# A change to a kernel

A Trainium2 kernel in raw Bass. Each change is traced through the code before it is run; then its result is given, and at the end why.

## The inputs

From the reference program:

~~~python
kernel_name = 'mk_conv_preact_d1_conv_nchw256_r4_735293'
_drawn_inputs = setup_inputs
def setup_inputs(seed: int=0):
    np.random.seed(seed)
    _w = jnp.asarray
    def _rec_inputs():
        import jax
        import jax.numpy as jnp
        _gk = jax.random.key(seed)
        x = -0.0002091 + 1 * jax.random.normal(jax.random.fold_in(_gk, 1), (32, 64, 56, 56), jnp.float32)
        return x
    x = _rec_inputs()
    def _L0_conv_setup():
        import jax, jax.numpy as jnp
        import numpy as np
        B, CIN, COUT, H, W, K, KH, KW = (32, 64, 64, 56, 56, 4, 3, 3)
        STRIDE, PAD = ((1, 1), [(1, 1), (1, 1)])
        key = jax.random.key(seed)
        ks = jax.random.split(key, 8)
        s_w = 1.0 / np.sqrt(CIN * KH * KW)
        return {'x': jax.random.normal(ks[0], (B, CIN, H, W), jnp.float32), 'weight': jax.random.normal(ks[1], (K, COUT, CIN, KH, KW), jnp.float32) * s_w, 'bias': jax.random.normal(ks[2], (K, COUT), jnp.float32) * s_w, 'fc1_w': jax.random.normal(ks[3], (K, CIN), jnp.float32) / np.sqrt(CIN), 'fc1_b': jax.random.normal(ks[4], (K,), jnp.float32) * 0.01, 'fc2_w': jax.random.normal(ks[5], (K, K), jnp.float32) / np.sqrt(K), 'fc2_b': jax.random.normal(ks[6], (K,), jnp.float32) * 0.01}
    _L0_conv_all = _L0_conv_setup()
    _L0_conv_in = {k: v for k, v in _L0_conv_all.items() if k in ('weight', 'bias', 'fc1_w', 'fc1_b', 'fc2_w', 'fc2_b')}
    del _L0_conv_all
    return {'x': x, 'L0_conv_weight': _L0_conv_in['weight'], 'L0_conv_bias': _L0_conv_in['bias'], 'L0_conv_fc1_w': _L0_conv_in['fc1_w'], 'L0_conv_fc1_b': _L0_conv_in['fc1_b'], 'L0_conv_fc2_w': _L0_conv_in['fc2_w'], 'L0_conv_fc2_b': _L0_conv_in['fc2_b']}
def setup_inputs(seed=0):
    import zlib
    import numpy as np
    out = dict(_drawn_inputs(seed))
    spreads = {}
    factors = {'L0_conv_bias': 3.014,
     'L0_conv_fc1_w': 8.0,
     'L0_conv_fc1_b': 8.0,
     'L0_conv_fc2_w': 8.0,
     'L0_conv_fc2_b': 8.0}
    for name, (base, spread) in spreads.items():
        noise = np.random.default_rng([zlib.crc32(name.encode()), seed]).standard_normal(out[name].shape)
        drawn = base * np.exp(spread * noise) if base else spread * noise
        out[name] = jnp.asarray(drawn.astype(out[name].dtype))
    for name, factor in factors.items():
        out[name] = (out[name] * factor).astype(out[name].dtype)
    return out
~~~

## The kernel

This version passes the check below. Parts that the changes do not touch are left out, as marked.

~~~python
import concourse.bass as bass
from concourse import mybir
from concourse.alu_op_type import AluOpType as ALU
from contextlib import ExitStack
B, C, H, W, K, TAPS = 32, 64, 56, 56, 4, 9
PAIRS = B // 2
P = 2 * C
PIX = H * W
CENTRE = 4
REGION = H // 2
ROWS = 7
GROUPS = REGION // ROWS
GN = ROWS * W
HALF = REGION * W
SLOTS = 3
SPLIT = HALF + 2 * GN + W
LAST_ROWS = (8, 8, 7, 5)
TAP_ORDERS = ((4, 3, 5, 0, 1, 2, 6, 7, 8), (4, 3, 5, 6, 7, 8, 0, 1, 2))
CHUNK = 448
CHUNKS = PIX // CHUNK
PIECES = ((0, 2), (2, 4), (4, 6), (6, 7))
PIECE_OF = (0, 0, 1, 1, 2, 2, 3)
GATE = 0
SUMMED = 2
XSCALE = 512.0
WLIMIT = 32768.0
EPS = 1e-5
ROOT_BITS = float(0x5F3759DF)
DOWN = 2.0 ** -40
FC1, BIAS, B1, FC2 = 0, K, 2 * K, 3 * K
SMALL = FC2 + K * (K + 1)
ONE, RANGE, WEIGHTS = K, K + 1, K + 2
SUMS = K + 2
TURNED = (2, 3, 0, 1)
X_RING = 4
WARM_PRODUCTS = (38, 8, 12, 5, 5, 4, 3)
EARLY = 4
GROUPED = 8
SUMS_AT = ((1, 2, 6), (1, 2, 2), (1, 2, 2), (1, 1, 8), (1, 0, 8), (1, 0, 1), (0, 2, 6), (0, 2, 4), (1, 0, 2))
SUMS_LATER = (1, 0, TAPS)
LED = 7
PART_ORDER = ((0, 0), (0, 1), (1, 0), (1, 1), (0, 2), (1, 2), (2, 0), (2, 1), (2, 2))
PARTS = tuple(slice(3 * row * C, 3 * (row + 1) * C) for row in (1, 0, 2))
def band(p, g, r):
    rows = LAST_ROWS if p == PAIRS - 1 else GROUPS * (ROWS,)
    at = sum(rows[:g])
    if r == 0:
        row = rows[-1] + at if g < GROUPS - 1 else 0
    else:
        row = REGION + at
    return row, rows[g], at * W
def mixed(p):
    return len(PARTS) * min(p + 1, EARLY) + (1 + p + 1 - EARLY if p >= EARLY else 0)
def mixtures(p):
    return len(PARTS) * min(p + 1, EARLY) + max(0, p + 1 - EARLY)
def shares(p, n=0):
    return n * K - max(0, n - 2) if p == 0 else K * (mixtures(p - 1) + n) - 1
def lows(p):
    return p + len(PARTS)
def dynamic_conv(nc, x, w_t, small, out):
    fp32, fp16 = mybir.dt.float32, mybir.dt.float16
    ACT, AX = mybir.ActivationFunctionType, mybir.AxisListType
    x_d = x.rearrange("(p i) c h w -> p (i c) (h w)", i=2)
    out_d = out.rearrange("(p i) c h w -> p (i c) (h w)", i=2)
    ctx = ExitStack()
    with ctx:
        def sb(name, shape, dt=fp32):
            return ctx.enter_context(nc.sbuf_tensor(name, shape, dt))
        def ps(name):
            return ctx.enter_context(nc.psum_tensor(name, [P, 512], fp32))
        def sem(name):
            return ctx.enter_context(nc.semaphore(name))
        x_sb = [sb(f"x{i}", [P, PIX]) for i in range(X_RING)]
        xh = [sb(f"xh{i}", [P, PIX], fp16) for i in range(2)]
        xl = [sb(f"xl{i}", [P, PIX], fp16) for i in range(2)]
        o_sb = [[sb(f"o{i}{r}", [P, HALF]) for r in range(2)] for i in range(2)]
        w_sb = sb("w_sb", [P, K, TAPS * C])
        mix = sb("mix", [P, TAPS * C])
        wh = [sb(f"wh{i}", [P, TAPS * C], fp16) for i in range(2)]
        wl = [sb(f"wl{i}", [P, TAPS * C], fp16) for i in range(2)]
        small_sb = sb("small_sb", [P, SMALL])
        ones = sb("ones", [P, P])
        scale = sb("scale", [P, P])
        eye = sb("eye", [P, C])
        eye_std = sb("eye_std", [P, C])
        half_power = sb("half_power", [P, 1])
        minus_half = sb("minus_half", [P, 1])
        b1_part = sb("b1_part", [P, K])
# ... lines 89 to 97 left out
        total = sb("total", [P, 1])
# ... lines 99 to 108 left out
        rstd = sb("rstd", [P, 1])
        fdiff = sb("fdiff", [P, K])
        sums = sb("sums", [P, SUMS])
# ... lines 112 to 114 left out
        ex = sb("ex", [P, K])
        exsum = sb("exsum", [P, 1])
        stdx = sb("stdx", [P, 1])
# ... lines 118 to 122 left out
        std = [sb(f"std{i}", [P, 1]) for i in range(2)]
# ... lines 124 to 128 left out
        acc = [[ps(f"acc{t}{r}") for r in range(2)] for t in range(SLOTS)]
        tiny = [ps(f"tiny{m}") for m in range(2)]
        s_small = sem("s_small")
        s_weights = [sem(f"s_weights{n}") for n in range(2)]
        s_range = sem("s_range")
# ... lines 134 to 138 left out
        s_summed = sem("s_summed")
        s_own = sem("s_own")
        s_mv = sem("s_mv")
        s_root = sem("s_root")
        s_first_std = sem("s_first_std")
        s_eye = sem("s_eye")
        s_const = sem("s_const")
        s_warm = sem("s_warm")
        s_wsquares = sem("s_wsquares")
        s_wnorms = sem("s_wnorms")
        x_piece = [sem(f"x_piece{n}") for n in range(len(PIECES))]
        x_in = [[sem(f"x_in{i}{n}") for n in range(2)] for i in range(X_RING)]
        dch = sem("dch")
# ... lines 152 to 156 left out
        s_sums = sem("s_sums")
        s_norm = sem("s_norm")
        s_fc1 = sem("s_fc1")
# ... lines 160 to 162 left out
        s_exp = sem("s_exp")
        s_part = sem("s_part")
        s_share = sem("s_share")
        s_bias = sem("s_bias")
        s_mix = sem("s_mix")
# ... lines 168 to 181 left out
        stored = [[sem(f"stored{i}{r}") for r in range(2)] for i in range(2)]
        def rows_of(t, half):
            return t[:, half * HALF:(half + 1) * HALF]
        halves = (slice(0, C), slice(C, P))
        last_pair = PAIRS - 1
        def high_inputs_made(engine, p, half):
            if p < EARLY:
                for n in (2 * half, 2 * half + 1):
                    engine.wait_ge(s_quarter[n], p + 1)
            else:
                engine.wait_ge(s_xh[half], p - EARLY + 1)
        def upper_rows(p, g):
            row, rows, at = band(p, g, 0)
            return out_d[p][:, row * W:(row + rows) * W], o_sb[p % 2][0][:, at:at + rows * W]
        def lower_rows(p, m, g):
            row, rows, at = band(p, g, 1)
            return out_d[p][halves[m], row * W:(row + rows) * W], o_sb[p % 2][1][halves[1 - m], at:at + rows * W]
        block = ctx.enter_context(nc.Block())
        @block.sync
        def _(sp):
            def load_quarter(p, n):
                if p >= X_RING:
                    for half in range(2):
                        sp.wait_ge(s_xl[half], p - X_RING + 1)
                pixels = slice(n * HALF // 2, (n + 1) * HALF // 2)
                sp.dma_start(x_sb[p % X_RING][:, pixels], x_d[p, :, pixels]).then_inc(x_in[p % X_RING][n % 2], 16)
            def quarter_landed(p, n):
                sp.wait_ge(x_in[p % X_RING][n % 2], 32 * (p // X_RING - (p % X_RING == 0)) + 16 * (n // 2 + 1))
            def cross_params(p):
                i = p % 2
                sp.wait_ge(s_par, p + 1)
                for m in range(2):
                    sp.dma_start(crossed[i][halves[1 - m], :], par[i][halves[m], :]).then_inc(s_outp[i], 16)
            def store_group(p, g):
                i, n = p % 2, GROUPS * p + g
                sp.wait_ge(s_res, 2 * n + 1)
                sp.dma_start(*upper_rows(p, g)).then_inc(stored[i][0], 16)
                sp.wait_ge(s_res, 2 * n + 2)
                for m in range(2):
                    sp.dma_start(*lower_rows(p, m, g)).then_inc(stored[i][1], 16)
            for n, (first, end) in enumerate(PIECES):
                pixels = slice(first * CHUNK, end * CHUNK)
                sp.dma_start(x_sb[0][:, pixels], x_d[0, :, pixels]).then_inc(x_piece[n], 16)
            for n, (piece, ks) in enumerate(((GATE, slice(0, 2)), (len(PIECES) - 1, slice(2, K)))):
                sp.wait_ge(x_piece[piece], 16)
                sp.dma_start(w_sb[:, ks, :], w_t[:, ks, :]).then_inc(s_weights[n], 16)
            sp.wait_ge(s_weights[0], 16)
            for n in range(4):
                load_quarter(1, n)
            cross_params(0)
            for p in range(2, X_RING):
                for n in range(4):
                    if n >= 2:
                        quarter_landed(p, n - 2)
                    else:
                        quarter_landed(p - 1, n + 2)
                    load_quarter(p, n)
            for p in range(PAIRS):
                for g in range(GROUPS if p < last_pair else GROUPS - 1):
                    store_group(p, g)
                    if g == 2 and p < last_pair:
                        cross_params(p + 1)
                    if p + X_RING < PAIRS and (p >= GROUPED or g == 2):
                        load_quarter(p + X_RING, 0 if p < GROUPED else g)
                if p < GROUPED:
                    for n in range(1, 4):
                        if n >= 2:
                            quarter_landed(p + X_RING, n - 2)
                        load_quarter(p + X_RING, n)
            i, g = last_pair % 2, GROUPS - 1
            sp.wait_ge(s_res, 2 * GROUPS * PAIRS - 1)
            sp.dma_start(*upper_rows(last_pair, g)).then_inc(stored[i][0], 16)
            sp.wait_ge(s_res_last, 1)
            sp.dma_start(*lower_rows(last_pair, 0, g)).then_inc(stored[i][1], 16)
            for i in range(2):
                for r in range(2):
                    sp.wait_ge(stored[i][r], 16 * (1 + r) * GROUPS * PAIRS // 2)
        summed = stats[:, 0, 6 * SUMMED:6 * (SUMMED + 1)].rearrange("p (h v) -> p h v", v=3)
        @block.gpsimd
        def _(pool):
            nc.gpsimd.memset(ones[:], 1.0)
            nc.gpsimd.memset(half_power[:], 0.5)
            nc.gpsimd.memset(minus_half[:], -0.5)
            nc.gpsimd.memset(summed[:, :, 0:1], CHUNK / 2).then_inc(s_counts, 1)
            nc.gpsimd.memset(scale[:], 1.0 / DOWN / WLIMIT)
            nc.gpsimd.memset(sums[:], 1.0 / C)
            nc.gpsimd.memset(eye[:], 0.0).then_inc(s_const, 1)
            pool.wait_ge(s_const, 1)
            nc.gpsimd.affine_select(out=eye[:], in_=eye[:], compare_op=ALU.not_equal, fill=1.0, base=0,
                                    pattern=[[-1, C]], channel_multiplier=1).then_inc(s_const, 1)
            pool.wait_ge(s_const, 2)
            nc.gpsimd.affine_select(out=eye[:], in_=eye[:], compare_op=ALU.not_equal, fill=1.0, base=-C,
                                    pattern=[[-1, C]], channel_multiplier=1).then_inc(s_const, 1)
            pool.wait_ge(s_small, 16)
            nc.gpsimd.tensor_scalar(b1_part[:], small_sb[:, B1:B1 + K], 1.0 / C, None,
                                    ALU.mult).then_inc(s_const, 1)
            pool.wait_ge(s_const, 4)
            def second_low_inputs(p):
                pool.wait_ge(s_xn[1], p + 1)
                high_inputs_made(pool, p, 1)
                pool.wait_ge(s_xl[0], p + 1)
                if p >= 2:
                    pool.wait_ge(s_conv, 2 * GROUPS * (p - 1))
                i = p % 2
                for start, end, done in ((HALF, SPLIT, s_xl_first), (SPLIT, PIX, s_xl[1])):
                    nc.gpsimd.tensor_tensor(xl[i][:, start:end], x_sb[p][:, start:end], xh[i][:, start:end],
                                            ALU.subtract).then_inc(done, 1)
            first_value = x_sb[0][:, SUMMED * CHUNK:SUMMED * CHUNK + 1]
            pool.wait_ge(s_counts, 1)
            pool.wait_ge(s_moments, 1)
            nc.gpsimd.tensor_scalar(moment_square[:], moments[:, 0:1], moments[:, 0:1], -0.5 / CHUNK, ALU.mult,
                                    ALU.mult).then_inc(s_square, 1)
            nc.gpsimd.tensor_scalar(summed[:, :, 1:2], moments[:, 0:1].unsqueeze(1).to_broadcast([P, 2, 1]), -1.0 / CHUNK,
                                    first_value, ALU.mult, ALU.add).then_inc(s_summed, 1)
            pool.wait_ge(s_square, 1)
            nc.gpsimd.tensor_scalar(moment_square[:], moment_square[:], 0.5 * EPS * PIX, None, ALU.add).then_inc(s_square, 1)
            pool.wait_ge(s_moments, 2)
            pool.wait_ge(s_square, 2)
            nc.gpsimd.tensor_scalar(summed[:, :, 2:3], moments[:, 1:2].unsqueeze(1).to_broadcast([P, 2, 1]), 0.5,
                                    moment_square[:], ALU.mult, ALU.add).then_inc(s_summed, 1)
            pool.wait_ge(s_mv, 1)
            nc.gpsimd.tensor_tensor(rstd[:], mv[:, 1:2], minus_half[:], ALU.pow).then_inc(s_root, 1)
            pool.wait_ge(s_wsquares, 1)
            nc.gpsimd.tensor_tensor(wnorms[:], wsquares[:], half_power[:], ALU.pow).then_inc(s_wnorms, 1)
            pool.wait_ge(s_first_std, 1)
            nc.gpsimd.tensor_scalar(eye_std[:], eye[:], std[0][:], WLIMIT, ALU.mult, ALU.mult).then_inc(s_eye, 1)
            for p in range(EARLY):
                second_low_inputs(p)
        @block.vector
        def _(dve):
            def links(p):
                return 5 * p + (p > 0)
            def link(n, ins):
                ins.then_inc(dch, 1)
                dve.wait_ge(dch, n)
            swap = [n ^ 1 for n in range(32)]
            def first_stats():
                for t in range(CHUNKS):
                    if t != SUMMED:
                        dve.wait_ge(x_piece[PIECE_OF[t]], 16)
                        ins = nc.vector.bn_stats(stats[:, 0, 6 * t:6 * t + 6], x_sb[0][:, t * CHUNK:(t + 1) * CHUNK])
                ins.then_inc(s_stats, 1)
                dve.wait_ge(s_summed, 2)
                exchange_stats(0)
            def chunk_stats(p, start=0, end=CHUNKS):
                for t in range(start, end):
                    if t == start:
                        for n in range(2):
                            dve.wait_ge(x_in[p % X_RING][n], 32 * (p // X_RING + (p % X_RING != 0)))
                    if t == 0:
                        dve.wait_ge(s_norm, p)
# ... lines 333 to 335 left out
                    elif t == 2:
                        dve.wait_ge(s_chunk, p)
                        nc.vector.tensor_scalar(stats[:, 0, 2:3], stats[:, 0, 2:3], EPS * PIX, None,
                                                ALU.add).then_inc(s_eps, 1)
                if end == CHUNKS:
                    ins.then_inc(s_stats, 1)
            def exchange_stats(p):
                dve.wait_ge(s_stats, p + 1)
                if p >= 1:
                    dve.wait_ge(s_eps, p)
                nc.vector.stream_shuffle(stats[:, 1, :], stats[:, 0, :], swap).then_inc(s_other, 1)
            def first_group_stats():
# ... lines 348 to 353 left out
                ts(gm[0][:], mv[:, 0:1], 1.0, None, ALU.mult)
                dve.wait_ge(s_const, 4)
                dve.wait_ge(s_small, 16)
                dve.wait_ge(gch, 1)
                ts(fdiff[:], small_sb[:, FC1:FC1 + K], diff[:], None, ALU.mult).then_inc(gch, 1)
                dve.wait_ge(gch, 2)
                dve.wait_ge(s_root, 1)
                deviation = dict(in0=mv[:, 1:2], scalar=1.0 / WLIMIT, in1=rstd[:], op0=ALU.mult, op1=ALU.mult)
                stt(out=sums[:, 0:K], in0=fdiff[:], scalar=rstd[:], in1=b1_part[:], op0=ALU.mult, op1=ALU.add)
                stt(out=sums[:, RANGE:RANGE + 1], **deviation).then_inc(s_sums, 1)
                ts(xsc[0][:], rstd[:], XSCALE, None, ALU.mult)
                ts(xof[0][:], mv[:, 0:1], -XSCALE, rstd[:], ALU.mult, ALU.mult).then_inc(s_norm, 1)
                stt(out=std[0][:], **deviation).then_inc(s_first_std, 1)
            def group_stats(p):
                tt, ts, stt = nc.vector.tensor_tensor, nc.vector.tensor_scalar, nc.vector.scalar_tensor_tensor
                n, i = 8 * (p - 1) + 2, p % 2
                def glink(n, ins):
                    ins.then_inc(gch, 1)
                    dve.wait_ge(gch, n)
# ... lines 373 to 376 left out
                ts(guess[:].bitcast(mybir.dt.int32), var.bitcast(mybir.dt.int32), -0.5, ROOT_BITS, ALU.mult,
                   ALU.add).then_inc(gch, 1)
                ts(vhalf[:], var, -0.5, None, ALU.mult)
                tt(diff[:], own[:, 0:1], mv[:, 0:1], ALU.subtract).then_inc(gch, 1)
                dve.wait_ge(gch, n + 4)
                stt(out=square[:], in0=guess[:], scalar=guess[:], in1=var, op0=ALU.mult, op1=ALU.mult).then_inc(gch, 1)
                ts(part_guess[:], guess[:], 0.375, None, ALU.mult)
                dve.wait_ge(gch, n + 5)
# ... lines 385 to 399 left out
                deviation = dict(in0=var, scalar=1.0 / WLIMIT, in1=rstd[:], op0=ALU.mult, op1=ALU.mult)
                stt(out=std[i][:], **deviation).then_inc(s_std, 1)
                stt(out=sums[:, 0:K], in0=fdiff[:], scalar=rstd[:], in1=b1_part[:], op0=ALU.mult, op1=ALU.add)
                dve.wait_ge(s_std, p)
                dve.wait_ge(s_bound, 1)
                tt(sums[:, RANGE:RANGE + 1], std[i][:], wbound[:], ALU.add).then_inc(s_sums, 1)
                ts(xsc[i][:], rstd[:], XSCALE, None, ALU.mult)
                ts(xof[i][:], mv[:, 0:1], -XSCALE, rstd[:], ALU.mult, ALU.mult).then_inc(s_norm, 1)
                if p < PAIRS - 1:
                    chunk_stats(p + 1, 0, 1)
            def logits(p):
                n = links(p)
                dve.wait_ge(s_fc1, 2 * (p + 1))
                fc2 = small_sb[:, FC2:SMALL].rearrange("p (j k) -> p j k", k=K + 1)
                link(n + 1, nc.vector.scalar_tensor_tensor(
                    out=prod[:], in0=tiny[p % 2][:, 0:K + 1].unsqueeze(1).to_broadcast([P, K, K + 1]), scalar=0.0,
                    in1=fc2, op0=ALU.max, op1=ALU.mult))
                link(n + 2, nc.vector.tensor_reduce(logit[:], prod[:], AX.X, ALU.add))
                nc.vector.tensor_reduce(nmax[:], logit[:], AX.X, ALU.max, negate=True).then_inc(s_logit, 1)
            def scale_step(p, k):
                n, i = links(p), p % 2
                if k == 0:
                    nc.vector.tensor_reduce(exsum[:], ex[:], AX.X, ALU.add).then_inc(dch, 1)
                elif k == 1:
                    dve.wait_ge(dch, n + 3)
                    nc.vector.scalar_tensor_tensor(out=stdx[:], in0=std[i][:], scalar=WLIMIT, in1=exsum[:],
                                                   op0=ALU.mult, op1=ALU.mult).then_inc(dch, 1)
                    nc.vector.tensor_scalar(wrange[:], tiny[i][:, RANGE:RANGE + 1], exsum[:], None,
                                            ALU.mult).then_inc(dch, 1)
                elif k == 2:
                    dve.wait_ge(dch, n + 5)
                    nc.vector.reciprocal(wsc[i][:], wrange[:]).then_inc(s_wsc, 1)
            def first_scale_step(k):
                if k == 0:
                    nc.vector.tensor_reduce(exsum[:], ex[:], AX.X, ALU.add).then_inc(dch, 1)
                    dve.wait_ge(s_range, 1)
                    nc.vector.tensor_scalar(total[:], tiny[1][:, WEIGHTS:WEIGHTS + 1], tiny[0][:, RANGE:RANGE + 1], None,
                                            ALU.add).then_inc(dch, 1)
                elif k == 1:
                    dve.wait_ge(dch, 4)
                    nc.vector.reciprocal(rsum[:], exsum[:]).then_inc(dch, 1)
                    nc.vector.reciprocal(rtotal[:], total[:]).then_inc(dch, 1)
                elif k == 2:
                    dve.wait_ge(dch, 6)
                    nc.vector.tensor_tensor(wsc[0][:], rsum[:], rtotal[:], ALU.mult).then_inc(s_wsc, 1)
            def share(p, k, part, done):
                columns = dict(out=mix[:, part], in0=w_sb[:, k, part])
                if done > shares(p):
                    dve.wait_ge(s_part, done)
                if k == 0:
                    ins = nc.vector.tensor_scalar(**columns, scalar1=ex[:, 0:1], scalar2=None, op0=ALU.mult)
                else:
                    ins = nc.vector.scalar_tensor_tensor(**columns, scalar=ex[:, k:k + 1], in1=mix[:, part],
                                                         op0=ALU.mult, op1=ALU.add)
                ins.then_inc(s_part, 1)
            def add_residual(p):
                centre = mix[:, CENTRE * C:(CENTRE + 1) * C]
                diagonal, scalar = (eye, stdx) if p >= 1 else (eye_std, exsum)
                nc.vector.scalar_tensor_tensor(out=centre, in0=diagonal[:], scalar=scalar[:], in1=centre,
                                               op0=ALU.mult, op1=ALU.add).then_inc(s_mix, 1)
            def mixture(p):
                dve.wait_ge(s_exp, p + 1)
                dve.wait_ge(s_wh, mixed(p - 1))
                done = shares(p)
                for k in range(K):
                    share(p, k, slice(0, TAPS * C), done + k)
                    scale_step(p, k)
                    params_step(p, k)
                dve.wait_ge(s_part, done + K)
                add_residual(p)
            def last_quarter(p):
                i = p % 2
                dve.wait_ge(s_norm, p + 1)
                if p >= 2:
                    dve.wait_ge(s_conv, 2 * GROUPS * (p - 1))
                pixels = slice(3 * HALF // 2, PIX)
                nc.vector.tensor_scalar(xh[i][:, pixels], x_sb[p][:, pixels], xsc[i][:], xof[i][:], ALU.mult,
                                        ALU.add).then_inc(s_quarter[3], 1)
            def first_mixture():
                dve.wait_ge(s_exp, 1)
                part = PARTS[0]
                dve.wait_ge(s_weights[0], 16)
                share(0, 0, part, 0)
                first_scale_step(0)
                share(0, 1, part, 1)
                first_scale_step(1)
                dve.wait_ge(s_weights[1], 16)
                share(0, 2, part, 2)
                first_scale_step(2)
                dve.wait_ge(s_part, 3)
                dve.wait_ge(s_eye, 1)
                add_residual(0)
                dve.wait_ge(s_mix, 1)
                share(0, 3, part, 3)
                for n, part in enumerate(PARTS[1:], 1):
                    if n == 2:
                        dve.wait_ge(s_share, 1)
                    for k in range(n - 1, K):
                        share(0, k, part, shares(0, n) + k - (n - 1))
                        if k == n:
                            low_part(n - 1)
                        if n == 1:
                            params_step(0, k)
                normalise_first_quarter()
                low_part(2)
            def mixture_in_parts(p):
                dve.wait_ge(s_exp, p + 1)
                dve.wait_ge(s_wh, mixed(p - 1))
                for n, part in enumerate(PARTS):
# ... lines 509 to 517 left out
                    if n == 0:
                        dve.wait_ge(s_part, done + K)
                        add_residual(p)
            def low_part(n):
                dve.wait_ge(s_wh, n + 1)
                part = PARTS[n]
                nc.vector.scalar_tensor_tensor(out=wl[0][:, part], in0=mix[:, part], scalar=wsc[0][:], in1=wh[0][:, part],
                                               op0=ALU.mult, op1=ALU.subtract).then_inc(s_wl, 1)
            def weights_bound():
                dve.wait_ge(s_range, 1)
                nc.vector.tensor_scalar(wbound[:], tiny[1][:, WEIGHTS:WEIGHTS + 1], 1.0 / C, None,
                                        ALU.mult).then_inc(s_bound, 1)
            def low_weights(p):
                i = p % 2
                dve.wait_ge(s_wh, mixed(p))
                if p >= 2:
                    dve.wait_ge(s_conv, 2 * GROUPS * (p - 1))
                nc.vector.scalar_tensor_tensor(out=wl[i][:], in0=mix[:], scalar=wsc[i][:], in1=wh[i][:],
                                               op0=ALU.mult, op1=ALU.subtract).then_inc(s_wl, 1)
            def low_inputs(p, half):
                i = p % 2
                dve.wait_ge(s_xn[half], p + 1)
                high_inputs_made(dve, p, half)
                if p >= 2:
                    dve.wait_ge(s_conv, 2 * GROUPS * (p - 1))
                nc.vector.tensor_tensor(rows_of(xl[i], half), rows_of(x_sb[p % X_RING], half),
                                        rows_of(xh[i], half), ALU.subtract).then_inc(s_xl[half], 1)
            def normalise(p, half):
                high_inputs_made(dve, p, half)
                i = p % 2
                v = rows_of(x_sb[p % X_RING], half)
                nc.vector.tensor_scalar(v, v, xsc[i][:], xof[i][:], ALU.mult, ALU.add).then_inc(s_xn[half], 1)
            def params_step(p, k):
                n, i = links(p), p % 2
                if k == 0:
                    if p >= 2:
                        dve.wait_ge(s_res, 2 * GROUPS * (p - 1))
                    nc.vector.tensor_scalar(par[i][:, 0:1], tiny[i][:, RANGE:RANGE + 1] if p else total[:], 1.0 / XSCALE, None,
                                            ALU.mult)
                    nc.vector.tensor_tensor(bprod[:], ex[:], small_sb[:, BIAS:BIAS + K], ALU.mult).then_inc(s_bias, 1)
                elif k == 1:
                    if p >= 1:
# ... lines 560 to 566 left out
            def high_strip(n):
                dve.wait_ge(s_norm, 1)
                pixels = slice(n * GN, (n + 1) * GN)
                nc.vector.tensor_scalar(xh[0][:, pixels], x_sb[0][:, pixels], xsc[0][:], xof[0][:], ALU.mult,
                                        ALU.add).then_inc(s_strip, 1)
            def normalise_first_quarter():
                dve.wait_ge(s_quarter[0], 1)
                v = x_sb[0][:, 0:HALF // 2]
                nc.vector.tensor_scalar(v, v, xsc[0][:], xof[0][:], ALU.mult, ALU.add).then_inc(s_scaled, 1)
# ... lines 576 to 621 left out
        def _(act):
            def normalise(p, half):
                i = p % 2
                act.wait_ge(s_xh[half], p - EARLY + 1)
                v = rows_of(x_sb[p % X_RING], half)
                nc.scalar.activation(v, v, ACT.Identity, bias=xof[i][:], scale=xsc[i][:]).then_inc(s_xn[half], 1)
            def normalise_quarter(p, n):
                i = p % 2
                act.wait_ge(s_quarter[n], p + 1)
                v = x_sb[p][:, n * HALF // 2:(n + 1) * HALF // 2]
                ins = nc.scalar.activation(v, v, ACT.Identity, bias=xof[i][:], scale=xsc[i][:])
                if n % 2 == 1:
                    ins.then_inc(s_xn[n // 2], 1)
            def high_quarter(p, n):
                i = p % 2
                act.wait_ge(s_norm, p + 1)
                if p >= 2:
                    act.wait_ge(s_conv, 2 * GROUPS * (p - 1))
                pixels = slice(n * HALF // 2, (n + 1) * HALF // 2)
                nc.scalar.activation(xh[i][:, pixels], x_sb[p][:, pixels], ACT.Identity,
                                     bias=xof[i][:], scale=xsc[i][:]).then_inc(s_quarter[n], 1)
            def first_high(first, end, done):
                act.wait_ge(s_norm, 1)
                pixels = slice(first * GN, end * GN)
                nc.scalar.activation(xh[0][:, pixels], x_sb[0][:, pixels], ACT.Identity,
                                     bias=xof[0][:], scale=xsc[0][:]).then_inc(done, 1)
            def high_from_x(p, half):
                i = p % 2
                act.wait_ge(s_norm, p + 1)
                if p >= 2:
                    act.wait_ge(s_conv, 2 * GROUPS * (p - 1))
                nc.scalar.activation(rows_of(xh[i], half), rows_of(x_sb[p % X_RING], half), ACT.Identity,
                                     bias=xof[i][:], scale=xsc[i][:]).then_inc(s_xh[half], 1)
            def high_weights(p):
                i = p % 2
                act.wait_ge(s_mix, p + 1)
                act.wait_ge(s_wsc, p + 1)
                if p >= 2:
                    act.wait_ge(s_conv, 2 * GROUPS * (p - 1))
                high, mixed_w = (t.rearrange("p (r n) -> p r n", r=3) for t in (wh[i], mix))
                for rows in (slice(1, 2), slice(0, 3, 2)) if p == EARLY else (slice(0, 3),):
                    nc.scalar.activation(high[:, rows], mixed_w[:, rows], ACT.Copy, scale=wsc[i][:]).then_inc(s_wh, 1)
            def high_weights_part(p, n):
                i = p % 2
                if n == 0:
                    act.wait_ge(s_mix, p + 1)
                    if p == 0:
                        act.wait_ge(s_part, K)
                    act.wait_ge(s_wsc, p + 1)
                    if p >= 2:
                        act.wait_ge(s_conv, 2 * GROUPS * (p - 1))
                else:
                    act.wait_ge(s_part, shares(p, n + 1))
                part = PARTS[n]
                nc.scalar.activation(wh[i][:, part], mix[:, part], ACT.Copy, scale=wsc[i][:]).then_inc(s_wh, 1)
            def first_share(n):
                act.wait_ge(s_exp, 1)
                nc.scalar.activation(mix[:, PARTS[n]], w_sb[:, 0, PARTS[n]], ACT.Copy,
                                     scale=ex[:, 0:1]).then_inc(s_share, 1)
            def squares():
                act.wait_ge(s_weights[0], 16)
                nc.scalar.activation(o_sb[0][0][:, 0:2 * TAPS * C], w_sb[:, 0:2, :].rearrange("p k n -> p (k n)"),
                                     ACT.Square, scale=DOWN, accum_out=wsquares[:]).then_inc(s_wsquares, 1)
            def sum_chunk():
                act.wait_ge(x_piece[PIECE_OF[SUMMED]], 16)
                start = SUMMED * CHUNK
                for n, what in enumerate((ACT.Identity, ACT.Square)):
                    nc.scalar.activation(o_sb[0][1][:, n * CHUNK:(n + 1) * CHUNK], x_sb[0][:, start:start + CHUNK], what,
                                         bias=x_sb[0][:, start:start + 1], scale=-1.0,
                                         accum_out=moments[:, n:n + 1]).then_inc(s_moments, 1)
            def own_means():
                act.wait_ge(s_summed, 1)
                act.wait_ge(s_stats, 1)
                nc.scalar.activation(means[:], stats[:, 0, :].rearrange("p (n v) -> p n v", v=3)[:, :, 1], ACT.Identity,
                                     scale=0.5 / CHUNKS, accum_out=own[:, 0:1]).then_inc(s_own, 1)
            def exponentials(p):
                act.wait_ge(s_logit, p + 1)
                nc.scalar.activation(ex[:], logit[:], ACT.Exp, bias=nmax[:]).then_inc(s_exp, 1)
            def results(p, g, regions=range(2)):
                i, n = p % 2, GROUPS * p + g
                for r in regions:
                    if g == 0:
                        if r == 0:
                            act.wait_ge(s_par, p + 1)
                        else:
                            act.wait_ge(s_outp[i], 32 * (p // 2 + 1))
                        if p == 0:
                            act.wait_ge(s_wsquares, 1)
                            act.wait_ge(s_moments, 2)
                        if p >= 2:
                            act.wait_ge(stored[i][r], 16 * (1 + r) * GROUPS * (p // 2))
                    act.wait_ge(s_conv, 2 * n + r + 1)
                    scales = (par, crossed)[r][i]
                    _, rows, at = band(p, g, r)
                    nc.scalar.activation(o_sb[i][r][:, at:at + rows * W], acc[n % SLOTS][r][:, 0:rows * W], ACT.Identity,
                                         bias=scales[:, 1:2], scale=scales[:, 0:1]).then_inc(s_res, 1)
            act.dma_start(small_sb[:], small).then_inc(s_small, 16)
# ... lines 719 to 761 left out
            for p in range(4, PAIRS):
# ... lines 763 to 785 left out
                else:
# ... lines 787 to 789 left out
                    act.wait_ge(s_res_last, 1)
                    act.dma_start(*lower_rows(p, 1, GROUPS - 1)).then_inc(stored[p % 2][1], 16)
        @block.tensor
        def _(pe):
            def image_sums(p):
                pe.wait_ge(s_sums, p + 1)
                if p >= 2:
                    pe.wait_ge(s_par, p - 1)
                for m in range(2):
                    nc.tensor.matmul(tiny[p % 2][halves[m], 0:SUMS], ones[halves[m], 0:C], sums[halves[m], :],
                                     start=True, stop=True).then_inc(s_fc1, 1)
            def first_range():
                pe.wait_ge(s_wnorms, 1)
                nc.tensor.matmul(tiny[1][:, WEIGHTS:WEIGHTS + 1], scale[:], wnorms[:],
                                 start=True, stop=True).then_inc(s_range, 1)
            def keep_warm(n):
                for _ in range(WARM_PRODUCTS[n]):
                    nc.tensor.matmul(acc[SLOTS - 1][0][:, 0:2 * P], ones[:].bitcast(fp16)[:, 0:P],
                                     ones[:].bitcast(fp16), start=True, stop=True)
            def products(p, g, weights, inputs, steps=range(TAPS), start=False, stop=False):
                i, n = p % 2, GROUPS * p + g
                for step in steps:
# ... lines 812 to 827 left out
            def high(p, g, steps=range(TAPS)):
                products(p, g, wh, xh, steps, start=True)
            def low(p, g, kind):
                weights, inputs = (wl, wh)[kind], (xh, xl)[kind]
                at = SUMS_AT[p] if p < len(SUMS_AT) else SUMS_LATER
                if at[:2] == (kind, g) and p + 1 < PAIRS:
                    products(p, g, weights, inputs, range(at[2]), stop=kind == 1)
                    image_sums(p + 1)
                    products(p, g, weights, inputs, range(at[2], TAPS), stop=kind == 1)
                else:
                    products(p, g, weights, inputs, stop=kind == 1)
            def slot_free(p, g):
                n = GROUPS * p + g
                if n >= SLOTS:
                    pe.wait_ge(s_res, 2 * (n - SLOTS + 1))
            pe.wait_ge(s_const, 1)
            keep_warm(0)
            pe.wait_ge(x_piece[len(PIECES) - 1], 16)
            keep_warm(1)
            pe.wait_ge(s_stats, 1)
            keep_warm(2)
            image_sums(0)
            keep_warm(3)
            first_range()
            keep_warm(4)
            pe.wait_ge(s_exp, 1)
            keep_warm(5)
            pe.wait_ge(s_part, K - 1)
            keep_warm(6)
            for n in range(len(PARTS)):
                steps = range(3 * n, 3 * n + 3)
                pe.wait_ge(s_wh, n + 1)
                for g in range(SLOTS):
                    if (n, g) == (0, 0):
                        pe.wait_ge(s_strip, 2)
# ... lines 863 to 873 left out
            for p in range(GROUPED):
# ... lines 875 to 887 left out
                if p >= EARLY:
                    pe.wait_ge(s_wh, max(mixed(p) - 1, mixed(p - 1) + 1))
                    for half in range(2):
                        high_inputs_made(pe, p, half)
# ... lines 892 to 942 left out
def kernel(x, L0_conv_weight, L0_conv_bias, L0_conv_fc1_w, L0_conv_fc1_b, L0_conv_fc2_w, L0_conv_fc2_b):
# ... lines 944 to 951 left out
    arrays = {
        "x": np.ascontiguousarray(x),
        "w_t": np.concatenate([w, w[:, turned]], axis=0),
        "small": np.ascontiguousarray(np.concatenate([
            np.tile(np.asarray(L0_conv_fc1_w).T, (2, 1)),
            np.concatenate([bias, bias[:, turned]], axis=0),
            np.tile(np.asarray(L0_conv_fc1_b)[None], (P, 1)),
            np.concatenate([np.tile(rows.reshape(1, K * (K + 1)), (C, 1)) for rows in (fc2, fc2[turned])], axis=0),
# ... lines 960 to 962 left out
    ins = [nc.dram_tensor(n, a.shape, mybir.dt.from_np(a.dtype), kind="ExternalInput").ap()
           for n, a in arrays.items()]
    out = nc.dram_tensor("out", (B, C, H, W), mybir.dt.float32, kind="ExternalOutput").ap()
# ... lines 966 to 969 left out
~~~

## The check

Each version is built for the chip and then run in the instruction-level simulator with its race detector on. The run must end, and the outputs must be finite and agree with the reference within bounds. A version can fail by a data race, a semaphore race, a deadlock, NaN or inf, wrong values, a read of memory that it has not written, or a refusal by the build. The simulator fills memory that was never written with NaN and refuses most reads of bytes that still belong to an earlier tile.

## Change 1, to the kernel above

~~~diff
--- before.py
+++ after.py
@@ -14,12 +14,12 @@
 HALF = REGION * W
 SLOTS = 3
 SPLIT = HALF + 2 * GN + W
-LAST_ROWS = (8, 8, 7, 5)
+LAST_ROWS = (8, 8, 8, 4)
 TAP_ORDERS = ((4, 3, 5, 0, 1, 2, 6, 7, 8), (4, 3, 5, 6, 7, 8, 0, 1, 2))
 CHUNK = 448
 CHUNKS = PIX // CHUNK
-PIECES = ((0, 2), (2, 4), (4, 6), (6, 7))
-PIECE_OF = (0, 0, 1, 1, 2, 2, 3)
+PIECES = ((0, 2), (2, 4), (4, 5), (5, 7))
+PIECE_OF = (0, 0, 1, 1, 2, 3, 3)
 GATE = 0
 SUMMED = 2
 XSCALE = 512.0
@@ -28,12 +28,14 @@
 ROOT_BITS = float(0x5F3759DF)
 DOWN = 2.0 ** -40
 FC1, BIAS, B1, FC2 = 0, K, 2 * K, 3 * K
+SUMMED_SHARES = 2
 SMALL = FC2 + K * (K + 1)
 ONE, RANGE, WEIGHTS = K, K + 1, K + 2
 SUMS = K + 2
+PART_SUM = slice(64, 64 + 3 * C)
 TURNED = (2, 3, 0, 1)
 X_RING = 4
-WARM_PRODUCTS = (38, 8, 12, 5, 5, 4, 3)
+WARM_PRODUCTS = (38, 8, 12, 6, 3, 3)
 EARLY = 4
 GROUPED = 8
 SUMS_AT = ((1, 2, 6), (1, 2, 2), (1, 2, 2), (1, 1, 8), (1, 0, 8), (1, 0, 1), (0, 2, 6), (0, 2, 4), (1, 0, 2))
@@ -49,12 +51,14 @@
     else:
         row = REGION + at
     return row, rows[g], at * W
+def transfers(p):
+    return sum(2 if q < GROUPED else GROUPS for q in range(p % 2, p, 2))
 def mixed(p):
     return len(PARTS) * min(p + 1, EARLY) + (1 + p + 1 - EARLY if p >= EARLY else 0)
 def mixtures(p):
     return len(PARTS) * min(p + 1, EARLY) + max(0, p + 1 - EARLY)
 def shares(p, n=0):
-    return n * K - max(0, n - 2) if p == 0 else K * (mixtures(p - 1) + n) - 1
+    return n * K - min(n, 1) - max(0, n - 2) if p == 0 else K * (mixtures(p - 1) + n) - 2
 def lows(p):
     return p + len(PARTS)
 def dynamic_conv(nc, x, w_t, small, out):
@@ -76,6 +80,9 @@
         o_sb = [[sb(f"o{i}{r}", [P, HALF]) for r in range(2)] for i in range(2)]
         w_sb = sb("w_sb", [P, K, TAPS * C])
         mix = sb("mix", [P, TAPS * C])
+        diagonals = sb("diagonals", [P, SUMMED_SHARES, C])
+        eye_exsum = sb("eye_exsum", [P, C])
+        part_mix = sb("part_mix", [P, 3 * C])
         wh = [sb(f"wh{i}", [P, TAPS * C], fp16) for i in range(2)]
         wl = [sb(f"wl{i}", [P, TAPS * C], fp16) for i in range(2)]
         small_sb = sb("small_sb", [P, SMALL])
@@ -142,6 +149,9 @@
         s_root = sem("s_root")
         s_first_std = sem("s_first_std")
         s_eye = sem("s_eye")
+        s_diagonal = sem("s_diagonal")
+        s_eye_exsum = sem("s_eye_exsum")
+        s_part_sum = sem("s_part_sum")
         s_const = sem("s_const")
         s_warm = sem("s_warm")
         s_wsquares = sem("s_wsquares")
@@ -190,11 +200,13 @@
                     engine.wait_ge(s_quarter[n], p + 1)
             else:
                 engine.wait_ge(s_xh[half], p - EARLY + 1)
-        def upper_rows(p, g):
+        def upper_rows(p, g, groups=1):
             row, rows, at = band(p, g, 0)
+            rows *= groups
             return out_d[p][:, row * W:(row + rows) * W], o_sb[p % 2][0][:, at:at + rows * W]
-        def lower_rows(p, m, g):
+        def lower_rows(p, m, g, groups=1):
             row, rows, at = band(p, g, 1)
+            rows *= groups
             return out_d[p][halves[m], row * W:(row + rows) * W], o_sb[p % 2][1][halves[1 - m], at:at + rows * W]
         block = ctx.enter_context(nc.Block())
         @block.sync
@@ -212,13 +224,13 @@
                 sp.wait_ge(s_par, p + 1)
                 for m in range(2):
                     sp.dma_start(crossed[i][halves[1 - m], :], par[i][halves[m], :]).then_inc(s_outp[i], 16)
-            def store_group(p, g):
-                i, n = p % 2, GROUPS * p + g
+            def store_groups(p, g, groups=1):
+                i, n = p % 2, GROUPS * p + g + groups - 1
                 sp.wait_ge(s_res, 2 * n + 1)
-                sp.dma_start(*upper_rows(p, g)).then_inc(stored[i][0], 16)
+                sp.dma_start(*upper_rows(p, g, groups)).then_inc(stored[i][0], 16)
                 sp.wait_ge(s_res, 2 * n + 2)
                 for m in range(2):
-                    sp.dma_start(*lower_rows(p, m, g)).then_inc(stored[i][1], 16)
+                    sp.dma_start(*lower_rows(p, m, g, groups)).then_inc(stored[i][1], 16)
             for n, (first, end) in enumerate(PIECES):
                 pixels = slice(first * CHUNK, end * CHUNK)
                 sp.dma_start(x_sb[0][:, pixels], x_d[0, :, pixels]).then_inc(x_piece[n], 16)
@@ -236,18 +248,22 @@
                     else:
                         quarter_landed(p - 1, n + 2)
                     load_quarter(p, n)
-            for p in range(PAIRS):
+            for p in range(GROUPED):
+                store_groups(p, 0, SLOTS)
+                cross_params(p + 1)
+                load_quarter(p + X_RING, 0)
+                store_groups(p, SLOTS)
+                for n in range(1, 4):
+                    if n >= 2:
+                        quarter_landed(p + X_RING, n - 2)
+                    load_quarter(p + X_RING, n)
+            for p in range(GROUPED, PAIRS):
                 for g in range(GROUPS if p < last_pair else GROUPS - 1):
-                    store_group(p, g)
+                    store_groups(p, g)
                     if g == 2 and p < last_pair:
                         cross_params(p + 1)
-                    if p + X_RING < PAIRS and (p >= GROUPED or g == 2):
-                        load_quarter(p + X_RING, 0 if p < GROUPED else g)
-                if p < GROUPED:
-                    for n in range(1, 4):
-                        if n >= 2:
-                            quarter_landed(p + X_RING, n - 2)
-                        load_quarter(p + X_RING, n)
+                    if p + X_RING < PAIRS:
+                        load_quarter(p + X_RING, g)
             i, g = last_pair % 2, GROUPS - 1
             sp.wait_ge(s_res, 2 * GROUPS * PAIRS - 1)
             sp.dma_start(*upper_rows(last_pair, g)).then_inc(stored[i][0], 16)
@@ -255,7 +271,7 @@
             sp.dma_start(*lower_rows(last_pair, 0, g)).then_inc(stored[i][1], 16)
             for i in range(2):
                 for r in range(2):
-                    sp.wait_ge(stored[i][r], 16 * (1 + r) * GROUPS * PAIRS // 2)
+                    sp.wait_ge(stored[i][r], 16 * (1 + r) * transfers(PAIRS + i))
         summed = stats[:, 0, 6 * SUMMED:6 * (SUMMED + 1)].rearrange("p (h v) -> p h v", v=3)
         @block.gpsimd
         def _(pool):
@@ -359,8 +375,8 @@
                 dve.wait_ge(gch, 2)
                 dve.wait_ge(s_root, 1)
                 deviation = dict(in0=mv[:, 1:2], scalar=1.0 / WLIMIT, in1=rstd[:], op0=ALU.mult, op1=ALU.mult)
-                stt(out=sums[:, 0:K], in0=fdiff[:], scalar=rstd[:], in1=b1_part[:], op0=ALU.mult, op1=ALU.add)
-                stt(out=sums[:, RANGE:RANGE + 1], **deviation).then_inc(s_sums, 1)
+                stt(out=sums[:, 0:K], in0=fdiff[:], scalar=rstd[:], in1=b1_part[:], op0=ALU.mult,
+                    op1=ALU.add).then_inc(s_sums, 1)
                 ts(xsc[0][:], rstd[:], XSCALE, None, ALU.mult)
                 ts(xof[0][:], mv[:, 0:1], -XSCALE, rstd[:], ALU.mult, ALU.mult).then_inc(s_norm, 1)
                 stt(out=std[0][:], **deviation).then_inc(s_first_std, 1)
@@ -431,8 +447,7 @@
                     nc.vector.reciprocal(wsc[i][:], wrange[:]).then_inc(s_wsc, 1)
             def first_scale_step(k):
                 if k == 0:
-                    nc.vector.tensor_reduce(exsum[:], ex[:], AX.X, ALU.add).then_inc(dch, 1)
-                    dve.wait_ge(s_range, 1)
+                    dve.wait_ge(s_range, 3)
                     nc.vector.tensor_scalar(total[:], tiny[1][:, WEIGHTS:WEIGHTS + 1], tiny[0][:, RANGE:RANGE + 1], None,
                                             ALU.add).then_inc(dch, 1)
                 elif k == 1:
@@ -454,8 +469,7 @@
                 ins.then_inc(s_part, 1)
             def add_residual(p):
                 centre = mix[:, CENTRE * C:(CENTRE + 1) * C]
-                diagonal, scalar = (eye, stdx) if p >= 1 else (eye_std, exsum)
-                nc.vector.scalar_tensor_tensor(out=centre, in0=diagonal[:], scalar=scalar[:], in1=centre,
+                nc.vector.scalar_tensor_tensor(out=centre, in0=eye[:], scalar=stdx[:], in1=centre,
                                                op0=ALU.mult, op1=ALU.add).then_inc(s_mix, 1)
             def mixture(p):
                 dve.wait_ge(s_exp, p + 1)
@@ -478,19 +492,23 @@
             def first_mixture():
                 dve.wait_ge(s_exp, 1)
                 part = PARTS[0]
-                dve.wait_ge(s_weights[0], 16)
-                share(0, 0, part, 0)
+                dve.wait_ge(s_const, 3)
+                for k in range(SUMMED_SHARES):
+                    nc.vector.tensor_scalar(diagonals[:, k, :], eye[:], ex[:, k:k + 1], None, ALU.mult).then_inc(s_diagonal, 1)
+                nc.vector.tensor_reduce(exsum[:], ex[:], AX.X, ALU.add).then_inc(dch, 1)
+                dve.wait_ge(s_weights[1], 16)
+                nc.vector.tensor_scalar(part_mix[:], w_sb[:, 2, part], ex[:, 2:3], None, ALU.mult).then_inc(s_part, 1)
+                dve.wait_ge(dch, 3)
+                nc.vector.tensor_scalar(eye_exsum[:], eye[:], exsum[:], None, ALU.mult).then_inc(s_eye_exsum, 1)
                 first_scale_step(0)
-                share(0, 1, part, 1)
+                dve.wait_ge(s_part, 1)
+                nc.vector.scalar_tensor_tensor(out=part_mix[:], in0=w_sb[:, 3, part], scalar=ex[:, 3:4], in1=part_mix[:],
+                                               op0=ALU.mult, op1=ALU.add).then_inc(s_part, 1)
                 first_scale_step(1)
-                dve.wait_ge(s_weights[1], 16)
-                share(0, 2, part, 2)
+                dve.wait_ge(s_part, 2)
+                dve.wait_ge(s_part_sum, 2)
+                nc.vector.tensor_tensor(mix[:, part], tiny[0][:, PART_SUM], part_mix[:], ALU.add).then_inc(s_part, 1)
                 first_scale_step(2)
-                dve.wait_ge(s_part, 3)
-                dve.wait_ge(s_eye, 1)
-                add_residual(0)
-                dve.wait_ge(s_mix, 1)
-                share(0, 3, part, 3)
                 for n, part in enumerate(PARTS[1:], 1):
                     if n == 2:
                         dve.wait_ge(s_share, 1)
@@ -524,7 +542,7 @@
                 nc.vector.scalar_tensor_tensor(out=wl[0][:, part], in0=mix[:, part], scalar=wsc[0][:], in1=wh[0][:, part],
                                                op0=ALU.mult, op1=ALU.subtract).then_inc(s_wl, 1)
             def weights_bound():
-                dve.wait_ge(s_range, 1)
+                dve.wait_ge(s_range, 3)
                 nc.vector.tensor_scalar(wbound[:], tiny[1][:, WEIGHTS:WEIGHTS + 1], 1.0 / C, None,
                                         ALU.mult).then_inc(s_bound, 1)
             def low_weights(p):
@@ -654,7 +672,7 @@
                                      bias=xof[i][:], scale=xsc[i][:]).then_inc(s_xh[half], 1)
             def high_weights(p):
                 i = p % 2
-                act.wait_ge(s_mix, p + 1)
+                act.wait_ge(s_mix, p)
                 act.wait_ge(s_wsc, p + 1)
                 if p >= 2:
                     act.wait_ge(s_conv, 2 * GROUPS * (p - 1))
@@ -664,9 +682,10 @@
             def high_weights_part(p, n):
                 i = p % 2
                 if n == 0:
-                    act.wait_ge(s_mix, p + 1)
                     if p == 0:
-                        act.wait_ge(s_part, K)
+                        act.wait_ge(s_part, shares(0, 1))
+                    else:
+                        act.wait_ge(s_mix, p)
                     act.wait_ge(s_wsc, p + 1)
                     if p >= 2:
                         act.wait_ge(s_conv, 2 * GROUPS * (p - 1))
@@ -709,7 +728,7 @@
                             act.wait_ge(s_wsquares, 1)
                             act.wait_ge(s_moments, 2)
                         if p >= 2:
-                            act.wait_ge(stored[i][r], 16 * (1 + r) * GROUPS * (p // 2))
+                            act.wait_ge(stored[i][r], 16 * (1 + r) * transfers(p))
                     act.wait_ge(s_conv, 2 * n + r + 1)
                     scales = (par, crossed)[r][i]
                     _, rows, at = band(p, g, r)
@@ -798,10 +817,33 @@
                 for m in range(2):
                     nc.tensor.matmul(tiny[p % 2][halves[m], 0:SUMS], ones[halves[m], 0:C], sums[halves[m], :],
                                      start=True, stop=True).then_inc(s_fc1, 1)
+            def first_sums():
+                pe.wait_ge(s_sums, 1)
+                for m in range(2):
+                    nc.tensor.matmul(tiny[0][halves[m], 0:RANGE], ones[halves[m], 0:C], sums[halves[m], 0:RANGE],
+                                     start=True, stop=True).then_inc(s_fc1, 1)
             def first_range():
+                pe.wait_ge(s_first_std, 1)
+                for m in range(2):
+                    nc.tensor.matmul(tiny[0][halves[m], RANGE:RANGE + 1], ones[halves[m], 0:C], std[0][halves[m], :],
+                                     start=True, stop=True).then_inc(s_range, 1)
                 pe.wait_ge(s_wnorms, 1)
                 nc.tensor.matmul(tiny[1][:, WEIGHTS:WEIGHTS + 1], scale[:], wnorms[:],
                                  start=True, stop=True).then_inc(s_range, 1)
+            def part_sum():
+                part = PARTS[0]
+                pe.wait_ge(s_weights[0], 16)
+                for k in range(SUMMED_SHARES):
+                    pe.wait_ge(s_diagonal, k + 1)
+                    for m in range(2):
+                        nc.tensor.matmul(tiny[0][halves[m], PART_SUM], diagonals[halves[m], k, :], w_sb[halves[m], k, part],
+                                         start=k == 0, stop=False)
+                pe.wait_ge(s_eye, 1)
+                pe.wait_ge(s_eye_exsum, 1)
+                centre = slice(PART_SUM.start + C, PART_SUM.start + 2 * C)
+                for m in range(2):
+                    nc.tensor.matmul(tiny[0][halves[m], centre], eye_exsum[halves[m], :], eye_std[halves[m], :],
+                                     start=False, stop=True).then_inc(s_part_sum, 1)
             def keep_warm(n):
                 for _ in range(WARM_PRODUCTS[n]):
                     nc.tensor.matmul(acc[SLOTS - 1][0][:, 0:2 * P], ones[:].bitcast(fp16)[:, 0:P],
@@ -846,14 +888,13 @@
             keep_warm(1)
             pe.wait_ge(s_stats, 1)
             keep_warm(2)
-            image_sums(0)
+            first_sums()
+            first_range()
             keep_warm(3)
-            first_range()
+            part_sum()
             keep_warm(4)
-            pe.wait_ge(s_exp, 1)
+            pe.wait_ge(s_part, 2)
             keep_warm(5)
-            pe.wait_ge(s_part, K - 1)
-            keep_warm(6)
             for n in range(len(PARTS)):
                 steps = range(3 * n, 3 * n + 3)
                 pe.wait_ge(s_wh, n + 1)
~~~

### Trace

**Step 1. Hunks in order.**
- `LAST_ROWS` becomes (8,8,8,4). `PIECES` and `PIECE_OF` move chunk 5 to piece 3.
- `SUMMED_SHARES`=2, `PART_SUM`=64:256, and `WARM_PRODUCTS` has six entries.
- New `transfers(p)`. `shares` is recounted (`s_part`).
- New SBUF `diagonals`, `eye_exsum`, `part_mix`. New semaphores `s_diagonal`, `s_eye_exsum`, `s_part_sum`.
- `upper_rows`, `lower_rows` and `store_groups` take `groups`. The SP loop is split at `GROUPED`. The final `stored` waits change.
- `first_group_stats` no longer writes `sums[:, RANGE]`; `s_sums` moves.
- `first_scale_step(0)` loses the reduce and waits `s_range` 3. `add_residual` serves p≥1 only.
- `first_mixture` is rebuilt on `tiny[0][:, PART_SUM]`. `weights_bound` waits `s_range` 3.
- ScalarE waits on `s_mix`, `s_part` and `stored` change.
- - TensorE gains `first_sums`, a longer `first_range` and `part_sum`, their new matmuls all in bank `tiny[0]`; its order and warm-up waits change.

**Step 2. Shapes.** 8+8+8+4=28 rows. 8·56=448 ≤ 512 columns. `band(15,g,0)` gives rows 4, 12, 20, 0 with lengths 8, 8, 8, 4, which covers 0..27. `PIECE_OF` matches `PIECES`: chunk 4 is in piece 2, chunks 5 and 6 in piece 3. The new SBUF is 512+256+768 bytes per partition, which is small.

**Step 3. Stores.** For p<8, `store_groups(p,0,3)` has n=4p+2 and waits `s_res` 8p+5 and 8p+6, the two results of group 2. `upper_rows` has row 7 and rows 21, so output rows 7..27 come from `o_sb` offset 0. Earlier, g=0,1,2 gave rows 7, 14, 21 at offsets 0, 7W, 14W, so the layout is the same. Lower rows are 28..48. `store_groups(p,3)` is the old group 3. Each such pair makes 2 upper and 4 lower DMAs.
- `transfers(2)`=2: waits 32 and 64, all of pair 0.
- `transfers(10)`=2+2+2+2+4=12 for q=0,2,4,6,8: exact.
- `transfers(16)`=8+16=24 and `transfers(17)`=24. Pair 15 makes 3+1 upper and 6+1+1 lower DMAs, which agrees.

Each wait is the full total of issued stores on that slot, and later stores depend on the waiting ScalarE instruction. The order of `cross_params` and `load_quarter` relative to group 2's waits is kept. No fault here.

**Step 4. `s_part` counts.** In part 0, `part_mix` is incremented twice and `mix` once, giving 3, and `shares(0,1)`=4−1=3. For n=1, k=0..3 waits 3,4,5,6 and ends at 7; `shares(0,2)`=8−1=7. For n=2, k=1..3 waits 7,8,9 and ends at 10; `shares(0,3)`=12−1−1=10 and `shares(1)`=4·3−2=10. All agree. `pe.wait_ge(s_part, 2)` is reachable. The body of `mixture_in_parts` is partly left out.

**Step 5. `s_mix`, `dch`, `s_range`.** Pair 0 no longer increments `s_mix`, so after `add_residual(p)` it holds p, which matches `act.wait_ge(s_mix, p)`. `dch`: `logits(0)` gives 2, the reduce 3, `total` 4, the reciprocals 6, as before; `dve.wait_ge(dch, 3)` guards `exsum`. `s_range` reaches 2+1=3. `s_fc1` still gets 2 from `first_sums`. `image_sums(1)` reads `sums[:, RANGE]`, written by the memset and by `group_stats`.

**Step 6. Deadlock?** `first_range` needs `s_first_std`, set at the end of `first_group_stats` with no TensorE dependency after `s_sums`. `part_sum` needs `s_diagonal`, `s_eye_exsum` and `s_eye`. VectorE issues the first two before `s_range` 3 and `s_part_sum` 2, and TensorE issues `first_range` earlier. No cycle shows.

**Step 7. Values of `part_sum`.** The product `diag(ex_k).T @ w_k` scales the rows by `ex_k`; partition p has its 1 at column p mod 64. The centre tap 4 lies in part 0 (columns 192:384) at offset C, matching `centre`. `eye_exsum.T @ eye_std` is exsum·std·WLIMIT on the diagonal, the old residual. `start=k == 0` opens each half in its own quadrants, and the later matmuls accumulate on set bits. A start clears bits only, so columns 0:6 keep their data. The two halves are different row tiles but write different quadrants. The arithmetic holds.

**Step 8. `first_range` against `logits(0)`.** Does TensorE write `tiny[0]` while VectorE reads it?
- TensorE: `first_sums` writes `tiny[0][halves[m], 0:RANGE]` and increments `s_fc1` to 2. It then waits `s_first_std` 1 and writes `tiny[0][halves[m], RANGE:RANGE + 1]`.
- VectorE: `logits(0)` waits `dve.wait_ge(s_fc1, 2 * (p + 1))`, which is 2, and reads `tiny[p % 2][:, 0:K + 1]` on all 128 partitions.

`s_first_std` is incremented in `first_group_stats`, which produces `s_sums` and so precedes `logits(0)` on VectorE. It does not place the write after the read. `logits` has no `s_range` wait, so the read is not placed after the write either. Both become ready once `first_sums` ends. The bytes differ (columns 0:5 against column 5), but bank and quadrants are the same. The Trainium skill, page "PSUM — Partial Sum Buffer", states that a TensorE write and a VectorE read in one bank and quadrant collide even on disjoint columns, and that guarding must go by bank. Before the change, the range column was written inside `image_sums(0)` under `s_fc1`, and `first_range` used `tiny[1]` alone. The VectorE call order is left out; the only printed `s_range` waits are in `first_scale_step` and `weights_bound`. On the printed lines this is an unordered bank access.

**Step 9. `part_sum` against `total`.** `first_scale_step(0)` waits `s_range` 3 and reads `tiny[0][:, RANGE:RANGE + 1]` as a pointer scalar. It is issued directly after the `eye_exsum` instruction. TensorE's last two matmuls wait `pe.wait_ge(s_eye_exsum, 1)` and write `tiny[0]` columns 128:192; the k=0,1 matmuls wait `s_weights[0]` and `s_diagonal`. None of them waits on `dch` 4, and VectorE waits `s_part_sum` only later, before the `mix` add. Both orders are open, and this does not depend on any omitted line. It is a second same-bank overlap, on disjoint columns.

**Step 10. Remaining places.**
- `part_sum` against the `logits(0)` read is ordered through `s_logit`, `s_exp` and `s_diagonal`.
- The `mix` add reads `PART_SUM` after `s_part_sum` 2, carried by the last matmuls; the same page states that matmuls complete in program order. It has one PSUM input.
- The `total` instruction has one PSUM tensor and one PSUM pointer scalar, which is allowed.
- The removed `dve.wait_ge(s_weights[0], 16)`: `share(0,0,PARTS[1])` reads `w_sb[:, 0]` after `s_part_sum` 2, which follows TensorE's wait on `s_weights[0]`. `s_range` 3 also implies it through `squares`.
- `eye` is read after `s_const` 3, and `eye_std` after `s_eye`.
- `image_sums(2)` rewrites `tiny[0]` after `s_par` 1; `params_step` follows the `mix` add on VectorE, though its increment line is left out.

**Step 11. Weighing.** Counts, store layout and values close. Two TensorE writes into bank `tiny[0]` have no semaphore path to VectorE reads of the same bank and quadrants. The first met is the range matmul against `logits(0)`; the second is `part_sum` against `total`. The columns are disjoint, so a detector working by bytes alone would let the run pass, but the check counts a PSUM bank conflict as a race. The forecast is a data race on `tiny[0]`.

Verdict before the run: it fails with a data race (chance of passing: 27 in 100).

### Result

The version failed with a data race.

~~~text
PsumBankConflict: PSUM bank conflict (core 0): DVE READ(tiny0) and the earlier PE WRITE(tiny0) both use PSUM bank 6, partitions 0-31, and nothing orders them: the earlier instruction is PE instruction #61 and engine DVE is only synchronized with PE instructions through #60.
Prior Instruction I-2825 :  PE Matmult wait:S[s_first_std]>=1 out=[dt.float32@tiny0_set+5:[[512, 64], [1, 1]]] in=[dt.float32@std0_set:[[1, 64], [1, 1]], dt.float32@ones_set:[[128, 64], [1, 64]]] start_tensor_calc=True stop_tensor_calc=True tile_size=(64, 64) tile_position=(0, 0)  update:S[s_range]++1
Current Instruction I-628 : DVE TensorScalarPtr wait:S[s_fc1]>=2 out=[dt.float32@prod_set:[[20, 128], [1, 20]]] in=[dt.float32@tiny0_set:[[512, 128], [0, 4], [1, 5]], 0, dt.float32@small_sb_set+12:[[32, 128], [1, 20]]] op0=AluOpType.max reverse0=False op1=AluOpType.mult reverse1=False apply_transpose=False is_tensor_scalar_addr=False is_scalar_tensor_tensor=True is_tensor_tensor_scan=False negate_second_output=False  update:S[dch]++1
~~~

## Trying a fix

Step 8 found it: PE #61, the `s_first_std` matmul into `tiny0+5`, is unordered with I-628, which waits `s_fc1` 2; DVE knows PE through #60. Step 9's `total` read is the same slip. Moving the range column to `tiny[1]` separates the banks for both.

~~~diff
--- before.py
+++ after.py
@@ -449,5 +449,5 @@
                 if k == 0:
                     dve.wait_ge(s_range, 3)
-                    nc.vector.tensor_scalar(total[:], tiny[1][:, WEIGHTS:WEIGHTS + 1], tiny[0][:, RANGE:RANGE + 1], None,
+                    nc.vector.tensor_scalar(total[:], tiny[1][:, WEIGHTS:WEIGHTS + 1], tiny[1][:, RANGE:RANGE + 1], None,
                                             ALU.add).then_inc(dch, 1)
                 elif k == 1:
@@ -826,6 +826,7 @@
                 pe.wait_ge(s_first_std, 1)
                 for m in range(2):
-                    nc.tensor.matmul(tiny[0][halves[m], RANGE:RANGE + 1], ones[halves[m], 0:C], std[0][halves[m], :],
+                    nc.tensor.matmul(tiny[1][halves[m], RANGE:RANGE + 1], ones[halves[m], 0:C], std[0][halves[m], :],
                                      start=True, stop=True).then_inc(s_range, 1)
+                pe.wait_ge(s_range, 2)
                 pe.wait_ge(s_wnorms, 1)
                 nc.tensor.matmul(tiny[1][:, WEIGHTS:WEIGHTS + 1], scale[:], wnorms[:],
~~~

`logits(0)` then shares its bank only with `first_sums`, and `total` reads `tiny[1]` after `s_range` 3 while `part_sum` fills `tiny[0]`. The weights matmul starts a group in the range column's bank, which clears bits and keeps data; the wait for `s_range` 2 keeps the two tile shapes apart and is reachable. The remaining risk is a fault in the left-out lines or in the new accumulation group, hidden so far. A pass is more likely than not. Chance of passing: 77 in 100.

The patched version passed the check.

The run confirms that the patched version passes the check; it was not run on a chip. The patch cures the fault and keeps `part_sum` in `tiny[0]`; the `total` read now uses `tiny[1]` alone. The added `pe.wait_ge(s_range, 2)` makes TensorE wait for its own range matmuls. "shares its bank only with `first_sums`" is false: `part_sum` writes `tiny[0]` too, ordered after `logits(0)` through `s_diagonal`.

## Why change 1 failed

The rule comes from the message and from the Trainium skill, page "PSUM — Partial Sum Buffer": two engines in one bank and quadrant need ordering even on disjoint columns. Before the change, column 5 was written inside `image_sums(0)`, whose matmuls carried `s_fc1`, so the wait in `logits(0)` covered it.

By that page, an overlap on the chip raises a collision error and can give the reader wrong data; whether the two overlap in time was not run.

The trace in hindsight. Step 8 decided it, naming the write, the read, both waits and the bank rule.

The message settles two points. Step 8 rested on the left-out VectorE call order; the run shows that no `s_range` wait orders the range matmul before `logits(0)`. Step 11 said that a detector working by bytes alone would let the run pass; for these two instructions it went by PSUM bank and partitions. Step 9's second overlap was not shown failing by a run, and the patched version no longer has it. Steps 4 and 10 rested partly on left-out lines of `mixture_in_parts` and `params_step`; the patched version, which does not touch them, raised no fault.

To carry over. When a change adds a matmul into a PSUM bank that VectorE or ScalarE also uses, list every read and write by those engines in that bank and in the quadrants that the matmul writes, whatever their columns, and check that a chain of semaphore waits places each of them before or after the new matmul. Splitting one matmul in two needs this check, since the reader's old wait may cover only the first part.
